# A change to a kernel

A Trainium2 kernel in raw Bass. Each change is traced through the code before it is run; then its result is given, and at the end why.

## The inputs

The reference program's inputs, by name, type and shape:

~~~text
L0_attn_X: float32 [1, 1024, 256]
L0_attn_Wq: float32 [256, 256]
L0_attn_Wk: float32 [256, 64]
L0_attn_Wv: float32 [256, 64]
L0_attn_Wo: float32 [256, 256]
L0_ffn_gate_weight: float32 [16, 256]
L0_ffn_expert_bias: float32 [16]
L0_ffn_gate_proj: float32 [16, 128, 256]
L0_ffn_up_proj: float32 [16, 128, 256]
L0_ffn_down_proj: float32 [16, 256, 128]
L0_ffn_shared_gate: float32 [128, 256]
L0_ffn_shared_up: float32 [128, 256]
L0_ffn_shared_down: float32 [256, 128]
L0_c: float32 [1, 256]
L0_wmod: float32 [256, 1536]
L1_attn_Wq: bfloat16 [4, 256, 256]
L1_attn_bq: bfloat16 [4, 256]
L1_attn_Wk: bfloat16 [4, 256, 256]
L1_attn_bk: bfloat16 [4, 256]
L1_attn_Wv: bfloat16 [4, 256, 256]
L1_attn_bv: bfloat16 [4, 256]
L1_attn_Wo: bfloat16 [4, 256, 256]
L1_attn_bo: bfloat16 [4, 256]
L1_ffn_gate_w: float32 [64, 256]
L1_ffn_gate_bias: float32 [64]
L1_ffn_w1: float32 [64, 64, 256]
L1_ffn_w2: float32 [64, 256, 64]
L1_ffn_shared_up: float32 [256, 256]
L1_ffn_shared_down: float32 [256, 256]
L1_c: float32 [1, 256]
L1_wmod: float32 [256, 1536]
~~~

## The kernel

This version passes the check below. Parts that the changes do not touch are left out, as marked.

~~~python
import concourse.bass as bass
from concourse import mybir
from concourse.alu_op_type import AluOpType as ALU
from contextlib import ExitStack
import itertools
import numpy as np
F32 = mybir.dt.float32
F32R = mybir.dt.float32r
BF16 = mybir.dt.bfloat16
I32 = mybir.dt.int32
ACT = mybir.ActivationFunctionType
AX = mybir.AxisListType
P = 128
T = 1024
D = 256
NJ = T // P
NC = D // P
HALF = 512
NH = T // HALF
BANKS = 8
EPS = 1e-5
HEADS, KV_HEADS, DH = 32, 8, 8
GQ = HEADS // KV_HEADS
# ... lines 24 to 28 left out
E0, G0, TOPG0, K0, SCALE0 = 16, 4, 2, 4, 2.5
E1, G1, TOPG1, K1, SCALE1 = 64, 8, 4, 6, 2.5
LAYERS = 4
class Order:
    def __init__(self, eng, sem):
        self.eng, self.sem, self.done, self.peak = eng, sem, 0, 0
    def mark(self, ins):
        ins.then_inc(self.sem, 1)
        self.done = self.done + 1
        return ins
    def settle(self):
        self.eng.wait_ge(self.sem, self.done)
    def link(self, ins):
        self.mark(ins)
        self.settle()
class Chip:
    def __init__(self, nc, ctx):
        self.nc, self.ctx = nc, ctx
        self.ps = ctx.enter_context(nc.psum_tensor("ps", [P, BANKS, HALF], F32))
        self.xT = self.sb("xT", [P, NC, T])
        self.h_hi = self.sb("h_hi", [P, NC, T], F32R)
# ... lines 50 to 55 stand in the diff
        self.warm, self.warmed = self.sb("warm", [P, 16]), 0
    def sb(self, name, shape, dt=F32, ctx=None):
        return (ctx or self.ctx).enter_context(self.nc.sbuf_tensor(name, shape, dt))
    def sem(self, name):
        return self.ctx.enter_context(self.nc.semaphore(name))
    def keep_busy(self, bank, n, width=HALF):
        for _ in range(n):
            self.nc.tensor.matmul(self.ps[:, bank, 0:width], self.ident[:], self.xT[:, 0, 0:width], start=True, stop=True)
    def warm_up(self, function):
        self.nc.scalar.activation(self.warm[:, self.warmed:self.warmed + 1], self.ident[:, 0:1], function)
        self.warmed += 1
def mod_col(chip, layer, which, c):
# ... lines 68 to 86 stand in the diff
        act.wait_ge(self.c_done, 16)
# ... lines 88 to 110 stand in the diff
        order.link(nc.vector.tensor_scalar(minus, gates, -1.0, None, ALU.mult))
        order.mark(nc.vector.tensor_scalar(sign, sign, 2.0, -1.0, ALU.mult, ALU.add))
# ... lines 113 to 119 stand in the diff
        self.xn = chip.sb(n + "xn", [P, 4, D], ctx=ctx) if xn is None else xn
        self.hf = chip.sb(n + "hf", [P, NC, HALF], ctx=ctx) if hf is None else hf
        self.shared = hf is not None
        self.st = chip.sb(n + "st", [P, 4, 6], ctx=ctx)
        if pair is None:
            self.all_mv = chip.sb(n + "mv", [P, 4, 2], ctx=ctx)[:]
            self.all_small = [chip.sb(n + s, [P, 4], ctx=ctx)[:] for s in ("var", "r0", "r1", "rs", "nm")]
            own = slice(0, 4)
        else:
            self.all_mv, self.all_small = pair.mv[:], [a[:] for a in pair.small]
            own = slice(name * 4, name * 4 + 4)
        self.mv, self.small = self.all_mv[:, own, :], [a[:, own] for a in self.all_small]
class PairTiles:
    def __init__(self, chip, ctx):
        self.mv = chip.sb("lnp_mv", [P, 8, 2], ctx=ctx)
        self.small = [chip.sb("lnp_" + s, [P, 8], ctx=ctx) for s in ("var", "r0", "r1", "rs", "nm")]
class NormPart:
    STATS, INVERT = 9, 2 + 3 * RSQRT_STEPS
    def __init__(self, nc, chip, tiles, layer, shift, scale, half, token_banks, back_banks, inverts=1, loaded=None):
        self.nc, self.chip, self.layer, self.shift, self.scale, self.half = nc, chip, layer, shift, scale, half
        self.token_banks, self.back_banks = token_banks, back_banks
        self.xn, self.hf, self.st, self.mv = tiles.xn, tiles.hf, tiles.st, tiles.mv
        self.shared = tiles.shared
        self.var, _, _, self.rstd, self.nmr = tiles.small
        self.all_mv, self.all_small, self.inverts = tiles.all_mv, tiles.all_small, inverts
        self.base = chip.marks
        chip.marks += self.STATS + (self.INVERT if inverts else 0)
        self.k = chip.parts
        chip.parts += 1
        self.loaded, self.turned = loaded, chip.turned_parts
        chip.turned_parts += loaded is None
        (self.tok_ready, self.rstd_ready, self.xn_act, self.xn_dve, self.back_ready,
         self.hi_ready, self.hf_ready, self.lo_ready, self.order_sem) = chip.part_sems
    def order(self, dve):
        order = Order(dve, self.order_sem)
        order.done = self.base
# ... lines 156 to 160 left out
    def columns(self):
        return slice(self.half * HALF, (self.half + 1) * HALF)
# ... lines 163 to 179 left out
        nc, order = self.nc, self.order(dve)
# ... lines 181 to 190 left out
        nc, order = self.nc, self.order(dve)
# ... lines 192 to 196 left out
        for step in range(RSQRT_STEPS):
# ... lines 198 to 216 left out
    def finish_act(self, act):
        chip, nc = self.chip, self.nc
# ... lines 219 to 221 left out
        nc.scalar.activation(self.hf[:, 0, :], chip.ps[:, self.back_banks[0], :], ACT.Identity,
                             bias=mod_col(chip, self.layer, self.shift, 0),
                             scale=mod_col(chip, self.layer, self.scale, 0)).then_inc(self.hi_ready, 1)
        act.wait_ge(self.hi_ready, 3 * self.k + 1)
        for c in range(NC):
            if c:
                act.wait_ge(self.hf_ready, self.k + 1)
            nc.scalar.activation(chip.h_hi[:, c, self.columns()], self.hf[:, c, :], ACT.Copy).then_inc(self.hi_ready, 1)
    def finish_scale(self, dve):
        chip, nc = self.chip, self.nc
# ... lines 232 to 234 left out
        nc.vector.tensor_scalar(self.hf[:, 1, :], chip.ps[:, self.back_banks[1], :],
                                mod_col(chip, self.layer, self.scale, 1), mod_col(chip, self.layer, self.shift, 1),
                                ALU.mult, ALU.add).then_inc(self.hf_ready, 1)
    def finish_low(self, dve):
        chip, nc = self.chip, self.nc
        for c in range(NC):
            if c:
                dve.wait_ge(self.hf_ready, self.k + 1)
            dve.wait_ge(self.hi_ready, 3 * self.k + 2 + c)
# ... lines 244 to 253 stand in the diff
        block = ctx.enter_context(nc.Block())
        xv = x.rearrange("a (j p) d -> p (a j) d", p=P)
        @block.sync
        def _(sp):
            sp.dma_start(chip.ident[:], ident).then_inc(id_in, 16)
# ... lines 259 to 266 stand in the diff
            att.split(pool, mod.ready)
        @block.tensor
        def _(pe):
            pe.wait_ge(id_in, 16)
            for half in range(NH):
                pe.wait_ge(x_in[half], 16)
                for c in range(NC):
                    for q in range(4):
                        last = nc.tensor.transpose(chip.ps[:, half * NC + c, q * P:(q + 1) * P],
# ... lines 276 to 287 stand in the diff
            for half in range(NH):
# ... lines 289 to 297 stand in the diff
                part.finish_low(dve)
        @block.scalar
        def _(act):
            for half in range(NH):
                for c in range(NC):
                    act.wait_ge(turned, half * NC + c + 1)
                    nc.scalar.activation(chip.xT[:, c, half * HALF:(half + 1) * HALF], chip.ps[:, half * NC + c, :],
                                         ACT.Copy).then_inc(kept, 1)
            mod.activate(act)
            for part in parts:
                part.scale_act(act)
            act.wait_ge(mod.ready, 1)
            for part in parts:
                part.finish_act(act)
def three_parts(pe_out, nc, w_hi, w_lo, m_hi, m_lo, chunks, opens=True, closes=True):
    n = 3 * len(chunks)
    i = 0
    for k in chunks:
        for w, m in ((w_hi, m_hi), (w_hi, m_lo), (w_lo, m_hi)):
            last = nc.tensor.matmul(pe_out, w(k), m(k), start=(opens and i == 0), stop=(closes and i == n - 1))
            i += 1
    return last
class Attention0Weights:
    loaded = True
    def __init__(self, nc, chip, ctx, wq, wk, wv, output, rep_q, rep_k, lanes):
        self.nc = nc
        self.sources = (wq, 0, D), (wk, D, D + 64), (wv, D + 64, D + 128)
        self.constants = rep_q, rep_k, lanes
        self.raw = chip.sb("ap_w", [P, NC, D + 2 * 64], ctx=ctx)
        self.wd = [chip.sb(f"ap_wd{i}", [P, NC, 5, 2, 64], F32R, ctx) for i in range(2)]
        self.wv = [chip.sb(f"ap_wv{i}", [P, NC, 64], F32R, ctx) for i in range(2)]
        self.rk = output.out[:, 0:4, :].rearrange("p j (g n) -> p (j g) n", n=P)
        self.rk_r = chip.sb("ap_rk_r", [P, KV_HEADS, P], F32R, ctx)
        self.rq = chip.sb("ap_rq", [P, 2, P], ctx=ctx)
        self.lane = chip.sb("ap_lane", [P, 2], ctx=ctx)
        self.w_in, self.c_in, self.w_split, self.r_ready, self.v_zeroed, self.order_sem = (
            chip.sem("ap_" + s) for s in ("w", "c", "split", "r", "vz", "sord"))
    def load(self, sp):
        rep_q, rep_k, lanes = self.constants
        for w, a, b in self.sources:
            sp.dma_start(self.raw[:, :, a:b], w.rearrange("(k p) n -> p k n", p=P)).then_inc(self.w_in, 16)
        sp.dma_start(self.rk, rep_k).then_inc(self.c_in, 16)
        sp.dma_start(self.rq[:], rep_q).then_inc(self.c_in, 16)
        sp.dma_start(self.lane[:], lanes).then_inc(self.c_in, 16)
    def split(self, pool, repq_r, id_r, ident, columns_ready):
        nc, order = self.nc, Order(pool, self.order_sem)
        pool.wait_ge(self.w_in, 48)
# ... lines 345 to 357 left out
        pool.wait_ge(self.c_in, 48)
# ... lines 359 to 363 left out
class Attention0:
    loaded = True
    KREPS = 4
    def __init__(self, nc, chip, ctx, wq, wk, wv, output, rep_q, rep_k, lanes):
        self.nc, self.chip, self.output = nc, chip, output
        self.qT = chip.sb("a_qT", [P, 5, T], F32R, ctx)
        self.krep = chip.sb("a_krep", [P, self.KREPS, T], F32R, ctx)
        self.vall = chip.sb("a_vall", [P, KV_HEADS, NJ, QUAD], ctx=ctx)
        self.repq_r = chip.sb("a_repq_r", [P, 2, P], F32R, ctx)
        self.id_r = chip.sb("a_id_r", [P, P], F32R, ctx)
        self.kk = [chip.sb(f"a_kk{i}", [P, GQ, T], F32R, ctx) for i in range(2)]
        self.zeroed, self.kk_done = (chip.sem("a_" + s) for s in ("zeroed", "kk_done"))
        self.weights = Attention0Weights(nc, chip, ctx, wq, wk, wv, output, rep_q, rep_k, lanes)
    def clear_some(self, dve):
        self.nc.vector.memset(self.kk[0][:].bitcast(mybir.dt.uint32), 0).then_inc(self.zeroed, 1)
    def clear_rest(self, pool):
        self.nc.gpsimd.memset(self.vall[:], 0.0).then_inc(self.weights.v_zeroed, 1)
        self.nc.gpsimd.memset(self.kk[1][:].bitcast(mybir.dt.uint32), 0).then_inc(self.zeroed, 1)
        pool.wait_ge(self.weights.v_zeroed, 1)
# ... lines 383 to 392 stand in the diff
    KREPS = att.KREPS
    REP_STEP = 1
    SLOTS, LAG = 4, 2
    SCALE = float(DH) ** -0.5
    BLOCKS, BLOCKS_Q = GQ * NJ, GQ * NH
    SCORE_BANKS, MAX_BANKS, MAX_SIZE, PVB = (0, 2), (4, 6), (2, 1), 7
    QA_STEP, QB_STEP, TURN_STEP = 3, 6, 4
    TURN_LAST, OUT_TURN, OUT_PRODUCTS = 3, 4, 6
    ao = att.output
    with ExitStack() as ctx:
        qT, krep, vall, repq_r, id_r, out, kk = att.qT, att.krep, att.vall, att.repq_r, att.id_r, att.output.out, att.kk
        weights = att.weights
# ... lines 405 to 414 left out
        (score_full, score_free, max_full, max_free, m_ready, pv_mm, o_out, zeroed, job_done, order_sem) = (
            chip.sem("ac_" + s) for s in ("sful", "sfre", "mful", "mfre", "mrdy", "pv", "out", "zero", "job", "ord"))
# ... lines 417 to 463 left out
        def m_until(blocks):
            taken = []
            done = m_until.blocks
# ... lines 467 to 490 left out
        def _(pe):
# ... lines 492 to 503 left out
            def job(k):
                t, half = JOBS[k]
                cols = slice(half * HALF, (half + 1) * HALF)
# ... lines 507 to 510 left out
            def values_weights():
                bank = s_bank(("v", 0))
                for half in range(NH):
                    cols = slice(half * HALF, (half + 1) * HALF)
# ... lines 515 to 526 left out
            def keys(g):
                bank = s_bank(("rep", g))
                if g == 0:
                    pe.wait_ge(weights.r_ready, 1)
# ... lines 531 to 551 left out
            def max_blocks(x):
                bank = m_bank(x)
                for i in range(m_place[x][1]):
# ... lines 555 to 560 left out
                    if qh == 0 and j == 0 and half == 0:
                        pe.wait_ge(att.kk_done, g * GQ + 2 * pair + tile + 1)
# ... lines 563 to 572 left out
                                            kk[group_of(u)[0] % 2][rows, head_of(pair, tile), kt * P:(kt + 1) * P],
                                            qb[rows, u % 2, :], start=True, stop=True)
                last.then_inc(score_full, 1)
            def values(step):
# ... lines 577 to 582 stand in the diff
                for h in range(GQ):
                    last = nc.tensor.matmul(ps[h * QUAD:(h + 1) * QUAD, PVB, :], vall[:, group_of(u)[0], kt, :],
                                            probs[:, step % SLOTS, h, :], start=(kt == 0), stop=(kt == STEPS - 1),
                                            skip_group_check=True)
# ... lines 587 to 594 left out
            pe.wait_ge(weights.w_split, 1)
# ... lines 596 to 647 left out
        def _(act):
# ... lines 649 to 652 left out
            def values_out(u):
# ... lines 654 to 656 left out
                nc.scalar.activation(ot[:, u % 2, :], ps[:, PVB, :], ACT.Copy).then_inc(o_out, 1)
# ... lines 658 to 663 left out
            def keep_keys(g):
                n, slot, _, _ = s_place["rep", g]
                act.wait_ge(score_full, n + 1)
                if g >= KREPS:
                    act.wait_ge(att.kk_done, (g - KREPS + 1) * GQ)
# ... lines 669 to 699 left out
            for u in range(UNITS):
                for kt in range(STEPS):
                    step = u * STEPS + kt
# ... lines 703 to 708 left out
                    if step >= SLOTS:
                        act.wait_ge(pv_mm, step - SLOTS + 1)
# ... lines 711 to 720 left out
        def _(dve):
            order = Order(dve, order_sem)
            def join(k):
                t, half = JOBS[k]
                dve.wait_ge(score_free, s_place["job", k][0] + 1)
                nc.vector.scalar_tensor_tensor(qT[:, t, half * HALF:(half + 1) * HALF],
                                               hi[:, k % 2, :].bitcast(F32), lane[:, 0:1],
                                               ps[:, SCORE_BANKS[s_place["job", k][1]], :],
                                               ALU.mult, ALU.add).then_inc(job_done, 1)
# ... lines 730 to 752 left out
            def outputs(u):
# ... lines 754 to 757 left out
                order.link(nc.vector.reciprocal(rinv[:, u % 2], turned[:, :, :, DH]))
                cols = out[:, qh * 4:(qh + 1) * 4, g * (GQ * DH):(g + 1) * (GQ * DH)]
                nc.vector.tensor_tensor(cols.rearrange("p q (h d) -> p q h d", h=GQ), turned[:, :, :, 0:DH],
                                        rinv[:, u % 2].unsqueeze(3).to_broadcast([P, 4, GQ, DH]), ALU.mult)\
# ... lines 762 to 767 stand in the diff
                find_max(x)
                if i in AT_JOB:
                    join(AT_JOB[i])
            for u in range(UNITS):
# ... lines 772 to 782 left out
        def _(pool):
            pool.wait_ge(att.zeroed, 3)
            for g in range(KV_HEADS):
# ... lines 786 to 789 left out
                for h in (0, 2, 1, 3):
                    rows = slice(h * QUAD, (h + 1) * QUAD)
                    nc.gpsimd.tensor_copy(kk[g % 2][rows, h, :], krep[rows, g % KREPS, :]).then_inc(att.kk_done, 1)
                if g == 1:
                    pool.wait_ge(att.kk_done, 2 * GQ)
                    ao.split(pool, nc.gpsimd)
                    pool.wait_ge(ao.w_split, 1)
class Attention0Output:
    def __init__(self, nc, chip, ctx, wo):
        self.nc, self.chip, self.wo = nc, chip, wo
        self.out = chip.sb("a_out", [P, NJ, D], ctx=ctx)
        self.w_hi, self.w_lo = (chip.sb("ao_w" + s, [P, NC, D], F32R, ctx)[:] for s in "hl")
        self.hf = chip.sb("ao_hf", [P, NC, HALF], ctx=ctx)
        self.w_raw = self.hf[:, 0, :].rearrange("p (k n) -> p k n", k=NC)
        self.w_in, self.w_split, self.turned, self.hi_done, self.lo_done, self.mm, self.added, self.order_sem = (
            chip.sem("ao_" + s) for s in ("wi", "ws", "turned", "hi", "lo", "mm", "add", "ord"))
    def load(self, sp):
        sp.dma_start(self.w_raw, self.wo.rearrange("(k p) n -> p k n", p=P)).then_inc(self.w_in, 16)
    def split(self, eng, ops):
        order = Order(eng, self.order_sem)
        eng.wait_ge(self.w_in, 16)
        order.link(ops.tensor_copy(self.w_hi, self.w_raw))
        ops.tensor_tensor(self.w_lo, self.w_raw, self.w_hi.bitcast(F32), ALU.subtract).then_inc(self.w_split, 1)
    def columns(self, half):
        return slice(half * HALF, (half + 1) * HALF)
# ... lines 815 to 820 left out
    def keep_hi(self, eng, copy, half, banks):
        for c in range(NC):
            eng.wait_ge(self.turned, half * NC + c + 1)
            copy(self.chip.h_hi[:, c, self.columns(half)], self.chip.ps[:, banks[c], :]).then_inc(self.hi_done, 1)
# ... lines 825 to 830 left out
    def product(self, pe, half, c, banks):
        cols = self.columns(half)
        pe.wait_ge(self.w_split, 1)
        pe.wait_ge(self.lo_done, (half + 1) * NC)
        three_parts(self.chip.ps[:, banks[c], :], self.nc,
                    lambda k: self.w_hi[:, k, c * P:(c + 1) * P], lambda k: self.w_lo[:, k, c * P:(c + 1) * P],
                    lambda k: self.chip.h_hi[:, k, cols], lambda k: self.chip.h_lo[:, k, cols],
                    range(NC)).then_inc(self.mm, 1)
    def residual(self, dve, half, banks):
        for c in range(NC):
            cols = self.columns(half)
            dve.wait_ge(self.mm, half * NC + c + 1)
            self.nc.vector.scalar_tensor_tensor(self.chip.xT[:, c, cols], self.chip.ps[:, banks[c], :],
                                                mod_col(self.chip, 0, 2, c), self.chip.xT[:, c, cols],
                                                ALU.mult, ALU.add).then_inc(self.added, 1)
    def done(self, eng, half):
        eng.wait_ge(self.added, (half + 1) * NC)
def attention0_output(nc, chip, ao, parts, beside, exp, T_BANKS, M_BANKS):
    with nc.Block() as block:
# ... lines 850 to 856 left out
        def _(pool):
            pool.wait_ge(parts[0].rstd_ready, parts[0].k + 1)
# ... lines 859 to 872 left out
        def _(dve):
# ... lines 874 to 876 left out
            parts[0].finish_scale(dve)
            parts[1].stats(dve)
            parts[0].finish_low(dve)
        @block.scalar
        def _(act):
            ao.keep_hi(act, lambda dst, src: nc.scalar.activation(dst, src, ACT.Copy), 1, T_BANKS)
            parts[0].scale_act(act)
            parts[0].scale_rest(act)
            parts[0].finish_act(act)
# ... lines 886 to 894 stand in the diff
        self.raw, self.hi, self.lo = sb("w", [P, NC, E]), sb("wh", [P, NC, E], F32R), sb("wl", [P, NC, E], F32R)
        self.bias, self.tri = sb("b", [P, E]), sb("tri", [P, G, G])
        (self.w_in, self.b_in, self.w_split, self.split_order, self.logit_mm, self.sig_done, self.score_turned,
         self.bias_added, self.kept, self.cw_ready, self.turned, self.ready, self.order_sem) = (
            chip.sem(n + s) for s in ("w", "b", "ws", "so", "lg", "sg", "st", "ba", "kp", "cwr", "tu", "rdy", "ord"))
        self.name = n
    def extend(self, ctx):
        chip, E, G = self.chip, self.E, self.G
        ES, JG = E // G, NJ * G
        sb = lambda name, shape, dt=F32: chip.sb(self.name + name, shape, dt, ctx)
# ... lines 905 to 913 left out
    def load(self, sp):
        gate_w, gate_b, tri = self.sources
        E, G = self.E, self.G
        sp.dma_start(self.raw[:], gate_w.rearrange("(k p) n -> p k n", p=P)).then_inc(self.w_in, 16)
        sp.dma_start(self.bias[:], gate_b.rearrange("(a e) -> a e", a=1).to_broadcast([P, E])).then_inc(self.b_in, 16)
        sp.dma_start(self.tri[:], tri[:, 0:G, 0:G]).then_inc(self.b_in, 16)
    def split(self, pool):
        order = Order(pool, self.split_order)
        pool.wait_ge(self.w_in, 16)
        order.link(self.nc.gpsimd.tensor_copy(self.hi[:], self.raw[:]))
        self.nc.gpsimd.tensor_tensor(self.lo[:], self.raw[:], self.hi[:].bitcast(F32), ALU.subtract)\
            .then_inc(self.w_split, 1)
    def logits(self, pe, half):
# ... lines 927 to 933 stand in the diff
    def turn_scores(self, pe):
        for j in range(NJ):
            if j % 4 == 0:
                pe.wait_ge(self.sig_done, j // 4 + 1)
            last = self.nc.tensor.transpose(self.chip.ps[:, self.BANK, j * self.E:(j + 1) * self.E],
                                            self.scoreT[:, j * P:(j + 1) * P], self.chip.ident[0:self.E, 0:self.E])
        last.then_inc(self.score_turned, 1)
    def turn(self, pe):
        pe.wait_ge(self.cw_ready, 1)
        for j in range(NJ):
            last = self.nc.tensor.transpose(self.chip.ps[0:self.E, self.BANK + j // 4, (j % 4) * P:(j % 4 + 1) * P],
                                            self.cw[:, j, :], self.chip.ident[:])
            if j % 4 == 3:
                last.then_inc(self.turned, 1)
# ... lines 948 to 954 stand in the diff
        self.nc.scalar.activation(self.score[:],
                                  self.chip.ps[:, self.BANK, 0:NJ * self.E].rearrange("p (j e) -> p j e", j=NJ), ACT.Copy)\
            .then_inc(self.kept, 1)
    def choose(self, dve, between):
        nc, E, G, top, top_groups, top_k, scaling = (self.nc, self.E, self.G, self.top, self.top_groups,
                                                     self.top_k, self.scaling)
        ES, JG = E // G, NJ * G
        score, biased, bias, tri_t, gsum, gmask, gfill, cmp_a, cmp_b, masked, replaced, best, wsum, winv, cw = (
            self.score, self.biased, self.bias, self.tri, self.gsum, self.gmask, self.gfill, self.cmp_a, self.cmp_b,
            self.masked, self.replaced, self.best, self.wsum, self.winv, self.cw)
        order = Order(dve, self.order_sem)
# ... lines 966 to 969 left out
        tt(biased[:], turned, bias[:].unsqueeze(1).to_broadcast([P, NJ, E]), ALU.add).then_inc(self.bias_added, 1)
# ... lines 971 to 1022 left out
        dve.wait_ge(self.kept, 1)
# ... lines 1024 to 1029 left out
        tt(cw[:], masked[:], winv[:].unsqueeze(2).to_broadcast([P, NJ, E]), ALU.mult).then_inc(self.cw_ready, 1)
    def keep(self, dve):
        for half in range(NH):
            dve.wait_ge(self.turned, half + 1)
            self.nc.vector.tensor_copy(self.cwT[:, half * HALF:(half + 1) * HALF],
                                       self.chip.ps[0:self.E, self.BANK + half, :]).then_inc(self.ready, 1)
class Experts:
    loaded = False
    RAWS, CWS = 2, 4
    def __init__(self, nc, chip, ctx, tag, source, gated, n_plain, n_experts, slots, lag, looped, early, turn_after,
                 tail_ups, tail_downs, hold=None):
        self.nc, self.chip, self.source, self.gated = nc, chip, source, gated
        self.n_plain, self.n_experts, self.n_units = n_plain, n_experts, source.shape[0]
        self.slots, self.lag, self.early, self.turn_after = slots, lag, early, turn_after
        self.tail_ups, self.tail_downs = tail_ups, tail_downs
        self.ahead = n_plain + lag
        self.loop_end = self.n_units - tail_ups
        self.static = self.loop_end - looped * slots
        self.loops = looped
        self.ups = 2 if gated else 1
        self.wup = self.ups * NC * P
        self.wall = self.wup + D
        self.name = n = f"e{tag}_"
        self.raw = [chip.sb(f"{n}raw{i}", [P, self.wall], ctx=ctx) for i in range(self.RAWS)]
        self.w_hi, self.w_lo = [], []
        if hold is not None:
            places = [a[:].rearrange("p m c (s n) -> p (m c s) n", n=self.wall) for a in hold]
            self.w_hi, self.w_lo = ([place[:, i, :] for i in range(slots)] for place in places)
        self.add_slots(early, ctx)
        self.zero = chip.sb(n + "zero", [P, 1], ctx=ctx)
        self.w_in = [chip.sem(f"{n}win{i}") for i in range(self.RAWS)]
        self.w_split, self.down_mm, self.order_sem = (chip.sem(n + s) for s in ("ws", "dm", "po"))
# ... lines 1062 to 1085 left out
    def load_unit(self, sp, e, i, pos):
# ... lines 1087 to 1089 left out
        sp.dma_start(self.raw[slot][:], self.source[e]).then_inc(self.w_in[slot], 16)
    def split_unit(self, pool, order, e, i, pos):
# ... lines 1092 to 1095 left out
        order.done = e + 1
# ... lines 1097 to 1100 left out
        pool.wait_ge(self.w_in[raw_slot], round_ * 16 + 16)
        order.link(nc.gpsimd.tensor_tensor(w_hi[:], raw[:], self.zero[:].to_broadcast(list(raw.shape)), ALU.add))
        nc.gpsimd.tensor_tensor(w_lo[:], raw[:], w_hi[:].bitcast(F32), ALU.subtract).then_inc(self.w_split, 1)
    def load(self, sp):
        for e in range(self.RAWS):
            self.load_unit(sp, e, 0, e)
    def load_rest(self, sp):
        for e in range(self.RAWS, self.early + self.RAWS):
            self.load_unit(sp, e, 0, e)
    def split(self, pool):
        order = Order(pool, self.order_sem)
        order.link(self.nc.gpsimd.memset(self.zero[:], 0.0))
        for e in range(self.early):
            self.split_unit(pool, order, e, 0, e)
def experts(nc, chip, tag, exp, layer, router, begun, next_parts, beside=(), mod=None, out=None, a=None):
    NP, LAG, S, PRE, STATIC, CWS = exp.n_plain, exp.lag, exp.slots, exp.ahead, exp.static, exp.CWS
# ... lines 1117 to 1123 stand in the diff
        router.extend(ctx)
        if a is None:
            a = chip.sb(n + "a", [P, 2, HALF], ctx=ctx)
        t = chip.sb(n + "t", [P, S, 2, HALF], ctx=ctx)
        cwb = chip.sb(n + "cwb", [P, CWS, 2, HALF], ctx=ctx)
        hf = chip.sb(n + "hf", [P, RINGS, HALF], ctx=ctx)
        hh = chip.sb(n + "hh", [P, RINGS, HALF], F32R, ctx)
        hl = chip.sb(n + "hl", [P, RINGS, HALF], F32R, ctx)
        cw_dram = nc.dram_tensor(n + "cwd", (E, T), F32).ap()
        first_mm, up_mm, a_done, t_done, hf_done, hh_done, hl_done, cw_out, added = (
            chip.sem(n + s) for s in ("fm", "um", "a", "t", "hf", "hh", "hl", "cwo", "add"))
        cw_in = [chip.sem(f"{n}cwi{i}") for i in range(CWS)]
        if out is not None:
            turned, kept, kept_dve, stored = (chip.sem("s_" + s) for s in ("turned", "kept", "kd", "stored"))
# ... lines 1138 to 1164 left out
        def _(sp):
            for e in range(exp.early + exp.RAWS, PRE + 1):
                exp.load_unit(sp, e, 0, e)
            for half in range(NH):
                cols = slice(half * HALF, (half + 1) * HALF)
                sp.wait_ge(router.ready, half + 1)
                sp.dma_start(cw_dram[:, cols], router.cwT[:, cols]).then_inc(cw_out, 16)
# ... lines 1172 to 1186 left out
            if out is not None:
                for half in range(NH):
                    for i in range(2):
                        if (half, i) == (1, 0):
                            sp.wait_ge(kept_dve, 1)
                        else:
                            sp.wait_ge(kept, half * (NH - 1) + i + 1)
# ... lines 1194 to 1196 left out
        def low_part(eng, op, v, ring, source, hl_free):
            eng.wait_ge(hh_done, v + 1)
            if hl_free:
                eng.wait_ge(down_mm, v - (RINGS - 1))
            op(hl[:, ring, :], source, hh[:, ring, :].bitcast(F32), ALU.subtract).then_inc(hl_done, 1)
        @block.gpsimd
        def _(pool):
            order = Order(pool, exp.order_sem)
            if not gated:
                pool.wait_ge(router.cw_ready, 1)
# ... lines 1207 to 1210 left out
            pool.wait_ge(router.cw_ready, 1)
# ... lines 1212 to 1219 left out
        def _(pe):
            def up_of(e, slot, half, u, parity, waits):
                cols = slice(half * HALF, (half + 1) * HALF)
# ... lines 1223 to 1235 left out
            def down_of(slot, half, v, ring, first=False, last=False):
# ... lines 1237 to 1244 left out
                for c in range(NC):
                    mm = product(c, w_hi, hl, False, last)
                mm.then_inc(down_mm, 1)
# ... lines 1248 to 1250 left out
            def down(d, half):
                v = exp.down_index(d, half)
                down_of(d % S, half, v, v % RINGS, d == 0, d == n_units - 1)
            def body(e, i, pos):
                for half in range(2):
                    up_of(e, pos % S, half, e * 2 + half, half, True)
                    down_of((pos - LAG) % S, half, (e - LAG) * 2 + half, (2 * (pos - LAG) + half) % RINGS)
            for e in range(NP):
                up(e, 0)
# ... lines 1260 to 1274 stand in the diff
                begun.turn_back(pe)
                chip.keep_busy(0, 5, D)
                begun.done(pe)
                router.logits(pe, 1)
                up(0, 1)
                router.turn_scores(pe)
# ... lines 1281 to 1324 left out
        def _(act):
# ... lines 1326 to 1340 left out
            def high_part(v, ring, source, wait_on, count, hh_free):
                act.wait_ge(wait_on, count)
                if hh_free:
                    act.wait_ge(down_mm, v - (RINGS - 1))
                nc.scalar.activation(hh[:, ring, :], source, ACT.Copy).then_inc(hh_done, 1)
# ... lines 1346 to 1422 left out
        def _(dve):
# ... lines 1424 to 1458 left out
            def residual(half):
                d, cols = exp.down_index(n_units - 1, half), slice(half * HALF, (half + 1) * HALF)
# ... lines 1461 to 1535 left out
class Attention1Weights:
    loaded = False
    SCALE = float(D) ** -0.5
    def __init__(self, nc, chip, ctx, matrices, biases):
        self.nc, self.matrices, self.biases = nc, matrices, biases
        self.raw = chip.sb("b_wraw", [P, 4, NC, D], BF16, ctx)
        self.b_raw = chip.sb("b_braw", [P, 4, LAYERS, NC], BF16, ctx)
        self.w = chip.sb("b_w", [P, 2, NC, D], F32R, ctx)
        self.w_in, self.vo_in, self.b_in, self.w_ready = (chip.sem("b_" + s) for s in ("win", "voin", "bin", "wok"))
# ... lines 1545 to 1552 left out
    def load(self, sp):
        self.load_qk(sp, 0)
        for n, m in enumerate(self.biases):
            sp.dma_start(self.b_raw[:, n], m.rearrange("l p c -> p l c")).then_inc(self.b_in, 16)
        self.load_vo(sp, 0)
# ... lines 1558 to 1561 left out
def attention1(nc, chip, weights, before, after, router, exp, qk):
    ps = chip.ps
# ... lines 1564 to 1566 left out
    T_BANK, O_BANK = 4, 6
# ... lines 1568 to 1570 left out
    with ExitStack() as ctx:
# ... lines 1572 to 1587 left out
        w_in, vo_in, b_in, w_ready = weights.w_in, weights.vo_in, weights.b_in, weights.w_ready
# ... lines 1589 to 1619 left out
        def _(pe):
# ... lines 1621 to 1651 left out
            def layer(i, last_layer):
# ... lines 1653 to 1676 left out
                def values(half, c, first=0, last=NJ):
# ... lines 1678 to 1686 left out
                    mm = three_parts(ps[:, O_BANK + c, :], nc,
# ... lines 1688 to 1742 left out
        def _(act):
# ... lines 1744 to 1760 left out
            def layer(i, last_layer):
# ... lines 1762 to 1819 left out
        def _(dve):
            order = Order(dve, osem)
            MARKS = NJ
            def low(dst, psum, bias, hi, sem):
                nc.vector.scalar_tensor_tensor(dst, psum, bias, hi.bitcast(F32), ALU.add, ALU.subtract)\
                    .then_inc(sem, 1)
# ... lines 1826 to 1836 left out
            def low_fold(i, bank):
# ... lines 1838 to 1840 left out
                nc.vector.tensor_tensor(b_all[:, 3, i, :], ps[:, bank + 1, 0:NC], b_all[:, 3, i, :], ALU.add)                    .then_inc(vo_lo_done, 1)
# ... lines 1842 to 1850 left out
            def layer(i, last_layer):
# ... lines 1852 to 1866 left out
                def low_turned(j):
                    dve.wait_ge(t_hi, i * NJ + (j + 1))
                    cols = slice(j * P, (j + 1) * P)
                    nc.vector.tensor_tensor(pt_lo[:, :, cols],
                                            ps[:, T_BANK:T_BANK + 2, :].rearrange("p b (k q) -> p (b k) q", q=P),
                                            pt_hi[:, :, cols].bitcast(F32), ALU.subtract).then_inc(t_lo, 1)
# ... lines 1873 to 1876 left out
                def residual(half, c):
                    dve.wait_ge(o_mm, LAST * OB + (half * NC + c + 1))
                    nc.vector.scalar_tensor_tensor(chip.xT[:, c, halfcols(half)], ps[:, O_BANK + c, :],
                                                   mod_col(chip, 1, 2, c), chip.xT[:, c, halfcols(half)],
                                                   ALU.mult, ALU.add).then_inc(o_lo, 1)
# ... lines 1882 to 1944 left out
def two_adaln_layers_kernel(nc: bass.Bass, x, c0, wmod0, wq0, wk0, wv0, wo0, router0, router_bias0, experts0,
                            c1, wmod1, wq1, bq1, wk1, bk1, wv1, bv1, wo1, bo1, router1, router_bias1, experts1,
                            ident, rep_q, rep_k, lanes, tri, out):
    with ExitStack() as ctx:
        chip = Chip(nc, ctx)
        with ExitStack() as stage:
            output = Attention0Output(nc, chip, stage, wo0)
            tiles = [NormTiles(chip, stage, half + 2, output.out[:, half * 4:(half + 1) * 4, :], output.hf)
                     for half in range(NH)]
# ... lines 1954 to 1972 stand in the diff
                begun = parts[1]
                parts = [NormPart(nc, chip, tiles[0], 1, 0, 1, 0, (6, 7), (0, 2)),
                         NormPart(nc, chip, tiles[1], 1, 0, 1, 1, (4, 5), (6, 7))]
                experts(nc, chip, "0", exp, 0, router, begun, parts, (weights,), mod)
            qk = [chip.sb("b_qk" + s, [P, 2, NC, T], F32R, stage) for s in "hl"]
            router = Router(nc, chip, stage, "1", router1, router_bias1, tri, E1, G1, TOPG1, K1, SCALE1)
            exp = Experts(nc, chip, stage, "1", experts1, False, experts1.shape[0] - E1 // 2, E1, 8, 5, 3, 8, 5, 0, 4, qk)
            begun = parts[1]
            parts = [NormPart(nc, chip, tiles[0], 1, 3, 4, 0, (4, 5), (0, 2)),
# ... lines 1982 to 1985 left out
def shape_constants():
# ... lines 1987 to 2001 left out
    tri = np.broadcast_to(np.tril(np.ones((8, 8), np.float32), -1), (P, 8, 8)).copy()
# ... lines 2003 to 2009 left out
def squared_weights(w1, w2, s_up, s_down):
# ... lines 2011 to 2013 left out
    down = np.concatenate([s_down.T.reshape(-1, i, D), w2.transpose(0, 2, 1)]).reshape(-1, P, D)
    return np.ascontiguousarray(np.concatenate([up, down], axis=2))
def kernel(**inputs):
# ... lines 2017 to 2019 left out
    cols = lambda v: v.reshape(NC, P).T
# ... lines 2021 to 2042 left out
~~~

## The check

Each version is built for the chip and then run in the instruction-level simulator with its race detector on. The run must end, and the outputs must be finite and agree with the reference within bounds. A version can fail by a data race, a semaphore race, a deadlock, NaN or inf, wrong values, a read of memory that it has not written, or a refusal by the build. The simulator fills memory that was never written with NaN and refuses most reads of bytes that still belong to an earlier tile. The race detector takes semaphore waits and drains, with what follows from them, as order. Queue order serves between TensorE's matmuls and transposes, except in the row-tile case below; on another engine it does not order a compute instruction's write after an earlier compute instruction's read, whatever the distance. It also counts as data races, when nothing orders them, two engines on one PSUM bank and 32-partition quadrant, reads included; two matmuls from different row tiles of one tiling mode into one bank and quadrant; and two Pool instructions in which different Q7 cores both read or both write the same 16 partitions, the cores being counted from each operand's start partition. A wait on an engine's compute instruction covers its earlier compute instructions. Most reads of SBUF or PSUM bytes last written under another tensor's name are refused, padding included.

## Change 1, to the kernel above

~~~diff
--- before.py
+++ after.py
@@ -50,6 +50,7 @@
         self.h_lo = self.sb("h_lo", [P, NC, T], F32R)
         self.ident = self.sb("ident", [P, P])
         self.mods = [self.sb(f"mod{i}", [P, 12]) for i in range(2)]
+        self.mod_tmp = self.sb("mod_t", [P, 3, 2, NC])
         self.part_sems = [self.sem("ln_" + s) for s in
                           ("tok", "rstd", "xna", "xnd", "back", "hi", "hf", "lo", "ord")]
         self.parts, self.turned_parts, self.marks = 0, 0, 0
@@ -68,19 +69,28 @@
     return chip.mods[layer][:, which * NC + c:which * NC + c + 1]
 class Modulation:
     loaded = False
-    def __init__(self, nc, chip, ctx, layer, c_cols, wmod):
+    def __init__(self, nc, chip, ctx, layer, c_cols, wmod, cut=0):
         n = f"mo{layer}_"
+        self.cut = cut
         self.nc, self.chip, self.mod, self.c_cols, self.wmod = nc, chip, chip.mods[layer], c_cols, wmod
         self.w = chip.sb(n + "w", [P, NC, 6 * D], ctx=ctx)
         self.c_in = chip.sb(n + "c", [P, NC], ctx=ctx)
         self.c_act = chip.sb(n + "ca", [P, NC], ctx=ctx)
-        self.tmp = chip.sb(n + "t", [P, 3, 2, NC], ctx=ctx)
+        self.tmp = chip.mod_tmp
         self.raw = chip.sb(n + "raw", [P, 6 * NC], ctx=ctx)
-        self.w_in, self.c_done, self.act_done, self.mm_done, self.kept, self.ready, self.order_sem = (
-            chip.sem(n + s) for s in ("w_in", "c_in", "act", "mm", "kept", "ready", "ord"))
+        self.w_in, self.rest_in, self.c_done, self.act_done, self.mm_done, self.kept, self.ready, self.order_sem = (
+            chip.sem(n + s) for s in ("w_in", "r_in", "c_in", "act", "mm", "kept", "ready", "ord"))
     def load(self, sp):
         sp.dma_start(self.c_in[:], self.c_cols).then_inc(self.c_done, 16)
-        sp.dma_start(self.w[:], self.wmod.rearrange("(k p) n -> p k n", p=P)).then_inc(self.w_in, 16)
+        if self.cut:
+            self.load_kinds(sp, range(self.cut), self.w_in)
+        else:
+            self.load_kinds(sp, range(6), self.w_in)
+    def load_rest(self, sp):
+        self.load_kinds(sp, range(self.cut, 6), self.rest_in)
+    def load_kinds(self, sp, kinds, sem):
+        cols = slice(kinds.start * D, kinds.stop * D)
+        sp.dma_start(self.w[:, :, cols], self.wmod.rearrange("(k p) n -> p k n", p=P)[:, :, cols]).then_inc(sem, 16)
     def split(self, pool):
         pass
     def activate(self, act):
@@ -88,23 +98,31 @@
         self.nc.scalar.activation(self.c_act[:], self.c_in[:], ACT.Silu).then_inc(self.act_done, 1)
     def products(self, pe, bank, kinds=range(6)):
         pe.wait_ge(self.act_done, 1)
-        pe.wait_ge(self.w_in, 16)
+        pe.wait_ge(self.rest_in if self.cut and kinds.stop == 6 else self.w_in, 16)
         for m in range(kinds.start * NC, kinds.stop * NC):
             for k in range(NC):
                 last = self.nc.tensor.matmul(self.chip.ps[:, bank, m:m + 1], self.w[:, k, m * P:(m + 1) * P],
                                              self.c_act[:, k:k + 1], start=(k == 0), stop=(k == NC - 1))
-        if kinds.stop == 6:
+        if kinds.stop in (self.cut, 6):
             last.then_inc(self.mm_done, 1)
     def keep(self, act, bank):
         act.wait_ge(self.mm_done, 1)
         self.nc.scalar.activation(self.raw[:], self.chip.ps[:, bank, 0:6 * NC], ACT.Copy).then_inc(self.kept, 1)
+    def columns_first(self, dve, source):
+        order = Order(dve, self.order_sem)
+        dve.wait_ge(self.mm_done, 1)
+        order.link(self.nc.vector.tensor_copy(self.mod[:, 0:2 * NC], source[:, 0:2 * NC]))
+        self.nc.vector.tensor_scalar(self.mod[:, NC:2 * NC], self.mod[:, NC:2 * NC], 1.0, None, ALU.add)\
+            .then_inc(self.ready, 1)
+        dve.wait_ge(self.ready, 1)
     def columns(self, dve, source, done):
-        nc, tmp = self.nc, self.tmp
+        nc, tmp, cut = self.nc, self.tmp, self.cut
         order = Order(dve, self.order_sem)
-        dve.wait_ge(done, 1)
-        order.link(nc.vector.tensor_copy(self.mod[:], source))
+        order.done = 1 if cut else 0
+        dve.wait_ge(done, 2 if cut else 1)
+        order.link(nc.vector.tensor_copy(self.mod[:, cut * NC:], source[:, cut * NC:]))
         by_kind = self.mod[:].rearrange("p (w c) -> p w c", c=NC)
-        scales, gates = by_kind[:, 1::3, :], by_kind[:, 2::3, :]
+        scales, gates = by_kind[:, 4:5, :] if cut else by_kind[:, 1::3, :], by_kind[:, 2::3, :]
         sign, size, minus = (tmp[:, i] for i in range(3))
         order.mark(nc.vector.tensor_scalar(scales, scales, 1.0, None, ALU.add))
         order.mark(nc.vector.tensor_scalar(sign, gates, 0.0, None, ALU.is_ge))
@@ -113,7 +131,7 @@
         order.link(nc.vector.tensor_tensor(size, gates, minus, ALU.max))
         order.link(nc.vector.tensor_scalar(size, size, 0.25, None, ALU.max))
         nc.vector.tensor_tensor(gates, sign, size, ALU.mult).then_inc(self.ready, 1)
-        dve.wait_ge(self.ready, 1)
+        dve.wait_ge(self.ready, 2 if cut else 1)
 class NormTiles:
     def __init__(self, chip, ctx, name, xn=None, hf=None, pair=None):
         n = f"ln{name}_"
@@ -244,10 +262,12 @@
             nc.vector.tensor_tensor(chip.h_lo[:, c, self.columns()], self.hf[:, c, :],
                                     chip.h_hi[:, c, self.columns()].bitcast(F32), ALU.subtract)\
                 .then_inc(self.lo_ready, 1)
+    def bank_read(self, eng):
+        eng.wait_ge(self.hf_ready, self.k + 1)
     def done(self, eng):
         eng.wait_ge(self.lo_ready, NC * self.k + NC)
-def first_norm(nc, chip, xt, parts, x, ident, att, mod):
-    MOD_BANK, FILL_BANK = 0, 4
+def first_norm(nc, chip, xt, parts, x, ident, att, mod, rest_bank):
+    MOD_BANK = 0
     with ExitStack() as ctx:
         x_in = [chip.sem(f"fl_x{i}") for i in range(NH)]
         id_in, turned, kept = (chip.sem("fl_" + s) for s in ("id", "turned", "kept"))
@@ -259,8 +279,10 @@
             for half in range(NH):
                 sp.dma_start(xt[:, half * 4:(half + 1) * 4, :], xv[:, half * 4:(half + 1) * 4, :])\
                     .then_inc(x_in[half], 16)
-            for weights in (mod, att):
-                weights.load(sp)
+            mod.load(sp)
+            att.load(sp)
+            mod.load_rest(sp)
+            att.output.load(sp)
         @block.gpsimd
         def _(pool):
             att.clear_rest(pool)
@@ -276,12 +298,11 @@
                                                    xt[:, half * 4 + q, c * P:(c + 1) * P], chip.ident[:])
                     last.then_inc(turned, 1)
             pe.wait_ge(kept, 1)
-            chip.keep_busy(FILL_BANK, 4, D)
-            mod.products(pe, MOD_BANK)
+            mod.products(pe, MOD_BANK, range(mod.cut))
             for part in parts:
                 part.turn_back(pe)
-            pe.wait_ge(kept, NH * NC)
-            chip.keep_busy(NH * NC - 1, 3)
+            parts[1].bank_read(pe)
+            mod.products(pe, rest_bank, range(mod.cut, 6))
         @block.vector
         def _(dve):
             att.clear_some(dve)
@@ -289,9 +310,9 @@
                 dve.wait_ge(x_in[half], 16)
                 parts[half].stats(dve)
             parts[-1].invert(dve)
+            mod.columns_first(dve, chip.ps[:, MOD_BANK, 0:6 * NC])
             for part in parts:
                 part.scale_dve(dve)
-            mod.columns(dve, chip.ps[:, MOD_BANK, 0:6 * NC], mod.mm_done)
             for part in parts:
                 part.finish_scale(dve)
             for part in parts:
@@ -383,10 +404,9 @@
         self.nc.gpsimd.memset(self.vall[:, :, :, DH:DH + 1], 1.0).then_inc(self.zeroed, 1)
     def load(self, sp):
         self.weights.load(sp)
-        self.output.load(sp)
     def split(self, pool, columns_ready):
         self.weights.split(pool, self.repq_r, self.id_r, self.chip.ident, columns_ready)
-def attention0_heads(nc, chip, att, norm, T_BANKS, M_BANKS):
+def attention0_heads(nc, chip, att, norm, mod, T_BANKS, M_BANKS):
     ps = chip.ps
     UNITS, STEPS = KV_HEADS * NH, NJ
     LEAD = 10
@@ -577,6 +597,8 @@
                 if step < 0:
                     return
                 u, kt = divmod(step, STEPS)
+                if step == 0:
+                    pe.wait_ge(mod.ready, 2)
                 pe.wait_ge(score_free, exps_done(u, kt))
                 if kt == 0 and u:
                     pe.wait_ge(o_out, u)
@@ -762,6 +784,7 @@
                     .then_inc(max_free, 1)
             nc.vector.memset(m4[:].bitcast(mybir.dt.uint32), 0).then_inc(zeroed, 1)
             dve.wait_ge(zeroed, 1)
+            mod.columns(dve, ps[:, PVB, 0:6 * NC], mod.mm_done)
             for k in range(2 * NH):
                 join(k)
             for i, x in enumerate(lead_blocks):
@@ -886,9 +909,11 @@
 class Router:
     loaded = False
     BANK = 6
-    def __init__(self, nc, chip, ctx, tag, gate_w, gate_b, tri, n_experts, n_groups, top_groups, top_k, scaling):
+    def __init__(self, nc, chip, ctx, tag, gate_w, gate_b, tri, n_experts, n_groups, top_groups, top_k, scaling,
+                 second_bank=7):
         self.nc, self.chip, self.sources, E, G = nc, chip, (gate_w, gate_b, tri), n_experts, n_groups
         self.E, self.G, self.top_groups, self.top_k, self.scaling = E, G, top_groups, top_k, scaling
+        self.logit_banks = self.BANK, second_bank
         ES, JG = E // G, NJ * G
         n = f"r{tag}_"
         sb = lambda name, shape, dt=F32: chip.sb(n + name, shape, dt, ctx)
@@ -927,7 +952,7 @@
         chip, E = self.chip, self.E
         pe.wait_ge(self.w_split, 1)
         cols = slice(half * HALF, (half + 1) * HALF)
-        three_parts(chip.ps[0:E, self.BANK + half, :], self.nc,
+        three_parts(chip.ps[0:E, self.logit_banks[half], :], self.nc,
                     lambda k: self.hi[:, k, :], lambda k: self.lo[:, k, :],
                     lambda k: chip.h_hi[:, k, cols], lambda k: chip.h_lo[:, k, cols],
                     range(NC)).then_inc(self.logit_mm, 1)
@@ -948,7 +973,7 @@
     def scores(self, act, half):
         act.wait_ge(self.logit_mm, half + 1)
         self.nc.scalar.activation(self.scoreT[:, half * HALF:(half + 1) * HALF],
-                                  self.chip.ps[0:self.E, self.BANK + half, :], ACT.Sigmoid)\
+                                  self.chip.ps[0:self.E, self.logit_banks[half], :], ACT.Sigmoid)\
             .then_inc(self.sig_done, 1)
     def keep_scores(self, act):
         act.wait_ge(self.bias_added, 1)
@@ -1117,7 +1142,7 @@
     gated, n_units, UPS, WUP, END = exp.gated, exp.n_units, exp.ups, exp.wup, exp.loop_end
     TU, TD = exp.tail_ups, exp.tail_downs
     w_hi, w_lo, w_split, down_mm, E = exp.w_hi, exp.w_lo, exp.w_split, exp.down_mm, exp.n_experts
-    RINGS, MOD_BANK = 4, 1
+    RINGS, MOD_BANK = 4, router.BANK + 1
     n = f"e{tag}_"
     with ExitStack() as ctx:
         exp.add_slots(S, ctx)
@@ -1260,15 +1285,16 @@
             if gated:
                 begun.turn_back(pe)
                 router.logits(pe, 0)
+                mod.products(pe, MOD_BANK, range(0, 3))
                 begun.done(pe)
                 router.logits(pe, 1)
-                mod.products(pe, MOD_BANK, range(0, 3))
+                down(0, 0)
                 router.turn_scores(pe)
-                down(0, 0)
                 up(0, 1)
                 mod.products(pe, MOD_BANK, range(3, 6))
+                down(0, 1)
                 pe.wait_ge(mod.kept, 1)
-                down(0, 1)
+                chip.keep_busy(MOD_BANK, 4, D)
                 router.turn(pe)
             else:
                 router.logits(pe, 0)
@@ -1954,19 +1980,20 @@
             with ExitStack() as inner:
                 att = Attention0(nc, chip, inner, wq0, wk0, wv0, output, rep_q, rep_k, lanes)
                 with ExitStack() as start:
-                    mod = Modulation(nc, chip, start, 0, c0, wmod0)
+                    mod = Modulation(nc, chip, start, 0, c0, wmod0, cut=2)
                     xt = chip.sb("x_tok", [P, NJ, D], ctx=start)
                     pair = PairTiles(chip, start)
                     parts = [NormPart(nc, chip, NormTiles(chip, start, half, pair=pair), 0, 0, 1, half,
                                       None, (6, 7) if half else (4, 5), inverts=2 * half, loaded=xt)
                              for half in range(NH)]
-                    first_norm(nc, chip, xt, parts, x, ident, att, mod)
+                    first_norm(nc, chip, xt, parts, x, ident, att, mod, BANKS - 1)
                 parts = [NormPart(nc, chip, tiles[0], 0, 3, 4, 0, (5, 6), (7, 4)),
                          NormPart(nc, chip, tiles[1], 0, 3, 4, 1, (1, 3), (1, 3))]
-                attention0_heads(nc, chip, att, parts[0], (4, 5), (6, 4))
+                attention0_heads(nc, chip, att, parts[0], mod, (4, 5), (6, 4))
             weights = Attention1Weights(nc, chip, stage, (wq1, wk1, wv1, wo1), (bq1, bk1, bv1, bo1))
             with ExitStack() as inner:
-                router = Router(nc, chip, inner, "0", router0, router_bias0, tri, E0, G0, TOPG0, K0, SCALE0)
+                router = Router(nc, chip, inner, "0", router0, router_bias0, tri, E0, G0, TOPG0, K0, SCALE0,
+                                second_bank=1)
                 exp = Experts(nc, chip, inner, "0", experts0, True, experts0.shape[0] - E0, E0, 4, 2, 2, 2, 0, 2, 3)
                 mod = Modulation(nc, chip, inner, 1, c1, wmod1)
                 attention0_output(nc, chip, output, parts, (router, mod), exp, (0, 1), (2, 3))
~~~

### Trace

1. Inventory in diff order.
- Chip gains `mod_t`, 48 bytes per partition.
- Modulation gains `cut`, `rest_in`, `load_rest`, `load_kinds` and `columns_first`. `tmp` now aliases `chip.mod_tmp`.
- `products` picks its semaphore and increments at `stop in (self.cut, 6)`. `columns` starts at column `cut*NC`.
- NormPart gains `bank_read`.
- `first_norm` reorders DMAs, drops two keep_busy calls and `pe.wait_ge(kept, NH * NC)`, and puts later products in bank 7.
- Heads: `columns` on DVE from bank PVB=7, and a PE wait before values step 0.
- Router: `logit_banks`, (6,1) in layer 0 and (6,7) in layer 1.
- Experts: MOD_BANK 1→7, with PE order changed.

2. Loads. With cut=2, `load` moves kinds 0..1, columns 0:512, onto `w_in`. `load_rest` moves 512:1536 onto `rest_in`. Each semaphore gets one DMA of 16, so a wait for 16 means all landed. `range(2)` waits on `w_in` and `range(2,6)` on `rest_in`. With cut=0, `load` moves all 1536 columns onto `w_in`, and the `rest_in` branch is never taken. The `c_act` guard `act_done` stays.

3. Product counts. Layer 0: m=0..3 goes to bank 0 and mm_done becomes 1; m=4..11 goes to bank 7 and mm_done becomes 2. Layer 1: stop 3 is not in (0,6), and stop 6 gives mm_done 1, which is what `keep` waits for. Does `start` at each column spoil earlier ones in the bank? It clears bits rather than data (the Trainium skill, PSUM page), and each column's group k=0,1 closes before the next opens. The values survive.

4. `columns_first`. It waits mm_done 1, copies four columns under `order.link`, adds 1.0 to mod[:,2:4], increments ready to 1 and waits. These are the scales of kind 1 and the shifts of kind 0, exactly what parts (layer 0, shift 0, scale 1) read. ACT waits ready 1 before `finish_act`. DVE itself waits before `finish_scale`. The in-place add follows a completed copy.

5. Can `first_norm` cycle? PE transposes, waits kept 1, then runs products needing act_done. ACT makes four copies needing turned 4, already issued by PE, then activates. DVE does stats, invert, then waits mm_done. PE's `turn_back` follows the products, and DVE's `scale_dve` follows `columns_first`, which needs nothing from `turn_back`. No cycle in these lines.

6. Bank 0: the products follow kept 1, ACT's read of bank 0. Bank 7: part 1 has back banks (6,7), and DVE reads 7 in `finish_scale`, which increments hf_ready. `bank_read` waits k+1=2 there, so part 1's read is finished. ACT reads only bank 6 in `finish_act`. The bank 7 write is ordered.

7. The dropped `kept` 4 wait. Its block was the closing keep_busy in bank 3. ACT's four copies precede `scale_act` in its queue, and PE reaches the end only after part 1's scaled tokens and the turned result were consumed. No later PE write in this block touches banks 1 to 3.

8. Lifetime. The late products read `mod.w` and `c_act`, tiles of `start`, which closes after `first_norm`. Nothing inside that block waits for mm_done 2. What orders reuse of these bytes is the end of `nc.Block()`, which is not printed. The passing version likewise ends with `finish_low` reading `hf` from `start` with no explicit wait by others, so the same boundary carries that. `mod.mod`, `mod_tmp` and the semaphores belong to chip, so the heads block reads no freed tile.

9. `columns` in heads. order.done starts at 1, matching the one mark of `columns_first`; the first link raises it to 2 and waits for 2. `done`=mm_done is awaited at 2. It copies mod[:,4:12] from bank 7 columns 4:12, all written. scales is by_kind[:,4:5,:], [P,1,2]; gates are kinds 2 and 5, [P,2,2], matching tmp slices [P,2,2]. Kind 1 is not incremented twice. ready becomes 2.

10. Does PE touch bank 7 in heads beforehand? Printed score banks start at 0 and 2, max banks at 4 (two) and 6 (one). `values` at step 0 waits mod.ready 2, after every DVE read of bank 7. DVE needs only mm_done 2, issued in the previous block, so that wait resolves. PE lines 596 to 647 are left out; no printed line writes PVB before step 0. Residual reads gates later, on DVE, which waited ready 2.

11. Pool's `att.split(pool, mod.ready)` passes a semaphore whose first increment now comes with `columns_first`. Lines 345 to 357 are hidden. Printed tiles of the split are not modulation columns, so an earlier release exposes no printed operand. DVE alone increments ready, in order.

12. Experts bank 1. begun's back banks are (1,3). `begun.done` waits for its lo_ready, which follows the hf and hi steps, so both banks are read. Then logits(1) writes bank 1. ACT reads it in `scores`, and `turn_scores` waits sig_done 2 at j=4. down(0,0) sits between: does it write bank 1? Earlier, modulation values of range(0,3) lay in bank 1 across down(0,0) and up(0,1) and had to survive, so neither writes it. down(0,1) comes after `turn_scores`, so ACT's read is complete.

13. Experts bank 7. parts[0] of the output stage had back banks (7,4); ACT read 7 before h_hi, and logits(0) needs that half's h. Products 0..3 then 3..6 write columns 0..11, disjoint. Before, logits(1) sat in bank 7 until scores, through the same stretch, so no later up there uses it. PE waits mod.kept before keep_busy and `turn` overwrite bank 7. Keep_busy reads ident and xT, both long written, and DVE changes xT only at the closing residual.

14. Deadlock in the new PE order. products(0,3) now precedes logits(1), and needs act_done from ACT lines that are left out. If ACT activated after scores(1) there would be a cycle; the printed lines do not say it does. down(0,0) likewise moves ahead of `turn_scores`; a cycle needs ACT, DVE or Pool to serve v=0 only after bias_added or score_turned. Those orders (1207 to 1210 and 1346 to 1535) are hidden, so this stays a residual risk. mod.kept needs only mm_done, issued before down(0,1).

15. Layer 1 router keeps 6 and 7, as before. `keep` and `turn` still use BANK and BANK+1. Space grows by 48 bytes, and two semaphores are added.

16. Weighing: no printed line gives a fault. The riskiest new access is the product write into bank 7 in `first_norm` with its later DVE read; `bank_read` closes the first side, `pe.wait_ge(mod.ready, 2)` the second. The leading alternative is a deadlock from step 14. The forecast is a pass.

Verdict before the run: it passes the check (chance of passing: 70 in 100).

### Result

The version passed the check. It also gave the right result on a Trainium2 chip.

## Why change 1 passed

A near version failed with a semaphore race:

~~~text
SemaphoreRace: PE (I-111) waits for semaphore $125 mo0_w_in >= 16, which can be met by SP (I-56) (incremented it to 16) and also by SP (I-63) (incremented it to 32): on hardware the wait may pass after either.
~~~

From that version to this one:

~~~diff
--- before.py
+++ after.py
@@ -51,4 +51,5 @@
         self.ident = self.sb("ident", [P, P])
         self.mods = [self.sb(f"mod{i}", [P, 12]) for i in range(2)]
+        self.mod_tmp = self.sb("mod_t", [P, 3, 2, NC])
         self.part_sems = [self.sem("ln_" + s) for s in
                           ("tok", "rstd", "xna", "xnd", "back", "hi", "hf", "lo", "ord")]
@@ -76,19 +77,19 @@
         self.c_in = chip.sb(n + "c", [P, NC], ctx=ctx)
         self.c_act = chip.sb(n + "ca", [P, NC], ctx=ctx)
-        self.tmp = chip.sb(n + "t", [P, 3, 2, NC], ctx=ctx)
+        self.tmp = chip.mod_tmp
         self.raw = chip.sb(n + "raw", [P, 6 * NC], ctx=ctx)
-        self.w_in, self.c_done, self.act_done, self.mm_done, self.kept, self.ready, self.order_sem = (
-            chip.sem(n + s) for s in ("w_in", "c_in", "act", "mm", "kept", "ready", "ord"))
+        self.w_in, self.rest_in, self.c_done, self.act_done, self.mm_done, self.kept, self.ready, self.order_sem = (
+            chip.sem(n + s) for s in ("w_in", "r_in", "c_in", "act", "mm", "kept", "ready", "ord"))
     def load(self, sp):
         sp.dma_start(self.c_in[:], self.c_cols).then_inc(self.c_done, 16)
         if self.cut:
-            self.load_kinds(sp, range(self.cut))
+            self.load_kinds(sp, range(self.cut), self.w_in)
         else:
-            self.load_kinds(sp, range(6))
+            self.load_kinds(sp, range(6), self.w_in)
     def load_rest(self, sp):
-        self.load_kinds(sp, range(self.cut, 6))
-    def load_kinds(self, sp, kinds):
+        self.load_kinds(sp, range(self.cut, 6), self.rest_in)
+    def load_kinds(self, sp, kinds, sem):
         cols = slice(kinds.start * D, kinds.stop * D)
-        sp.dma_start(self.w[:, :, cols], self.wmod.rearrange("(k p) n -> p k n", p=P)[:, :, cols]).then_inc(self.w_in, 16)
+        sp.dma_start(self.w[:, :, cols], self.wmod.rearrange("(k p) n -> p k n", p=P)[:, :, cols]).then_inc(sem, 16)
     def split(self, pool):
         pass
@@ -98,5 +99,5 @@
     def products(self, pe, bank, kinds=range(6)):
         pe.wait_ge(self.act_done, 1)
-        pe.wait_ge(self.w_in, 32 if self.cut and kinds.stop == 6 else 16)
+        pe.wait_ge(self.rest_in if self.cut and kinds.stop == 6 else self.w_in, 16)
         for m in range(kinds.start * NC, kinds.stop * NC):
             for k in range(NC):
~~~

The first products need only the first two kinds of `wmod`, while the other four kinds may still be arriving. The easiest place to break is therefore the PE wait before `range(mod.cut)`. With `cut=2`, `mod.load` sends columns 0:512 with `w_in` and `load_rest` sends 512:1536 with `rest_in`. `pe.wait_ge(self.rest_in if self.cut and kinds.stop == 6 else self.w_in, 16)` then meets one increment of 16 on each semaphore.

In the near version both DMAs raised `w_in`. The message names that wait: PE (I-111) for `mo0_w_in >= 16`, met by SP (I-56) at 16 and by SP (I-63) at 32. The rule is in the message and on the Trainium skill's DMA page: two DMAs in flight on one semaphore can fill its count between them before the first has fully landed. So the early products could have read unlanded weights.

Two more places hold by printed lines. The late products write bank 7 only after `parts[1].bank_read(pe)`, and PE overwrites it in `values` only after `pe.wait_ge(mod.ready, 2)`. `columns` now runs in the heads block, after `start` has closed, so its scratch comes from `chip.mod_tmp`. The near version still took it from `start`; whether that alone would fail was not run.

The trace in hindsight. Step 2 decided it: one DMA per semaphore, so 16 means all landed. Step 8 closed the scratch lifetime through `mod_tmp`, and steps 6 and 10 closed bank 7.

Step 13 is false at "through the same stretch": logits(1) held bank 7 only until `turn_scores`, before `down(0, 0)` and `up(0, 1)`. The modulation values now hold it across both, and across `down(0, 1)`. The banks those calls use are left out, so only the pass closes this for the simulator.

Steps 8, 10, 11, 13 and 14 leaned on left-out lines. The pass settles step 14's doubt about a cycle and step 11's about the earlier `ready`.

To carry over. When one DMA load is split so that work can start on the first piece, check that each piece has its own semaphore, or that the first wait cannot be met by the second piece's increments. When work moves to a later block, check that its scratch tiles outlive the old one.
